# Expert-weight staging goes from two raw slots to three, with the start-up loads reordered and their semaphore split

A Trainium2 kernel in raw Bass, reviewed for correctness before it was run.

## The reference

~~~python
import numpy as np
import jax
import jax.numpy as jnp
def _softmax(x, axis=-1):
    return jax.nn.softmax(x, axis=axis)
def _gelu(x):
    return jax.nn.gelu(x, approximate=True)
def _silu(x):
    return jax.nn.silu(x)
def _sigmoid(x):
    return jax.nn.sigmoid(x)
def _layernorm(x, axis=-1, eps=1e-05):
    m = jnp.mean(x, axis=axis, keepdims=True)
    v = jnp.var(x, axis=axis, keepdims=True)
    return (x - m) / jnp.sqrt(v + eps)
def _scatter_add(tgt, idx, src, axis=0):
    return tgt.at[idx].add(src)
def _segment_sum(src, seg, n):
    return jax.ops.segment_sum(src, seg, n)
kernel_name = 'mk_adaln_attn_ffn_d1_seqx_r8_472c04'
def setup_inputs(seed: int=0):
    np.random.seed(seed)
    _w = jnp.asarray
    def _rec_inputs():
        import jax
        import jax.numpy as jnp
        _rk = jax.random.key(seed)
        x = -0.0005207 + 1.001 * jax.random.normal(jax.random.fold_in(_rk, 1), (8, 256, 128), jnp.float32)
        _lenS = 256 - jax.random.randint(jax.random.fold_in(_rk, 7), (8,), 0, max(1, 256 // 4) + 1, jnp.int32)
        _lenS2 = 256 - jax.random.randint(jax.random.fold_in(_rk, 8), (8,), 0, max(1, 256 // 4) + 1, jnp.int32)
        fside_Bx8_0 = jax.random.uniform(jax.random.fold_in(_rk, 11), (8, 8), jnp.float32, 0.0, 0.556406)
        condB_sharedgateprob = jax.random.uniform(jax.random.fold_in(_rk, 12), (8,), jnp.float32, 0.0, 0.794948)
        itok_B_0_2 = jax.random.randint(jax.random.fold_in(_rk, 13), (8,), 0, 3, jnp.int32)
        return (x, fside_Bx8_0, condB_sharedgateprob, itok_B_0_2)
    x, fside_Bx8_0, condB_sharedgateprob, itok_B_0_2 = _rec_inputs()
    def _L0_cond_setup():
        import jax, jax.numpy as jnp
        import numpy as np
        E, B, S, D, F = (8, 2, 128, 128, 512)
        key = jax.random.key(seed)
        ks = jax.random.split(key, 9)
        sc_d = 1.0 / np.sqrt(D)
        sc_f = 1.0 / np.sqrt(F)
        hidden_states = jax.random.normal(ks[0], (B, S, D), dtype=jnp.float32)
        gating_probs = jax.nn.softmax(jax.random.normal(ks[1], (B, E), dtype=jnp.float32), axis=-1)
        shared_gate_prob = jax.nn.sigmoid(jax.random.normal(ks[2], (B, 1), dtype=jnp.float32))
        Wg = jax.random.normal(ks[3], (E, D, F), dtype=jnp.float32) * sc_d
        Wu = jax.random.normal(ks[4], (E, D, F), dtype=jnp.float32) * sc_d
        Wd = jax.random.normal(ks[5], (E, F, D), dtype=jnp.float32) * sc_f
        Sg = jax.random.normal(ks[6], (D, F), dtype=jnp.float32) * sc_d
        Su = jax.random.normal(ks[7], (D, F), dtype=jnp.float32) * sc_d
        Sd = jax.random.normal(ks[8], (F, D), dtype=jnp.float32) * sc_f
        return {'hidden_states': hidden_states, 'gating_probs': gating_probs, 'shared_gate_prob': shared_gate_prob, 'Wg': Wg, 'Wu': Wu, 'Wd': Wd, 'Sg': Sg, 'Su': Su, 'Sd': Sd}
    _L0_cond_all = _L0_cond_setup()
    _L0_cond_in = {k: v for k, v in _L0_cond_all.items() if k in ('Wg', 'Wu', 'Wd', 'Sg', 'Su', 'Sd')}
    del _L0_cond_all
    def _L0_attn_setup():
        import jax, jax.numpy as jnp
        import numpy as np
        D_MODEL = 128
        NUM_HEADS = 16
        HEAD_DIM = D_MODEL // NUM_HEADS
        LN_EPS = 0.001
        key = jax.random.key(seed)
        ks = jax.random.split(key, 10)
        B, T = (2, 256)
        s = 1.0 / np.sqrt(D_MODEL)
        return {'x': jax.random.normal(ks[0], (B, T, D_MODEL), dtype=jnp.float32), 'Wq': jax.random.normal(ks[1], (D_MODEL, D_MODEL), dtype=jnp.float32) * s, 'Wk': jax.random.normal(ks[2], (D_MODEL, D_MODEL), dtype=jnp.float32) * s, 'Wv': jax.random.normal(ks[3], (D_MODEL, D_MODEL), dtype=jnp.float32) * s, 'Wg': jax.random.normal(ks[4], (D_MODEL, D_MODEL), dtype=jnp.float32) * s, 'bg': jnp.zeros((D_MODEL,), dtype=jnp.float32), 'Wo': jax.random.normal(ks[5], (D_MODEL, D_MODEL), dtype=jnp.float32) * s, 'bo': jnp.zeros((D_MODEL,), dtype=jnp.float32), 'ln_gamma': jnp.ones((D_MODEL,), dtype=jnp.float32), 'ln_beta': jnp.zeros((D_MODEL,), dtype=jnp.float32)}
    _L0_attn_all = _L0_attn_setup()
    _L0_attn_in = {k: v for k, v in _L0_attn_all.items() if k in ('Wq', 'Wk', 'Wv', 'Wg', 'bg', 'Wo', 'bo', 'ln_gamma', 'ln_beta')}
    del _L0_attn_all
    def _L0_cond2_setup():
        import jax, jax.numpy as jnp
        import numpy as np
        NEG_INF = -1e+30
        key = jax.random.key(seed)
        k1, k2, k3, k4, k5 = jax.random.split(key, 5)
        B, S, D, A = (16, 128, 128, 32)
        hidden = jax.random.normal(k1, (B, S, D), dtype=jnp.float32)
        W1 = jax.random.normal(k2, (D, A), dtype=jnp.float32) / np.sqrt(D)
        b1 = jax.random.normal(k3, (A,), dtype=jnp.float32) * 0.01
        v = jax.random.normal(k4, (A,), dtype=jnp.float32) / np.sqrt(A)
        prompt_type_ids = jax.random.randint(k5, (B,), 0, 3, dtype=jnp.int32)
        return {'hidden': hidden, 'W1': W1, 'b1': b1, 'v': v, 'prompt_type_ids': prompt_type_ids}
    _L0_cond2_all = _L0_cond2_setup()
    _L0_cond2_in = {k: v for k, v in _L0_cond2_all.items() if k in ('W1', 'b1', 'v')}
    del _L0_cond2_all
    def _L0_ffn_setup():
        import jax, jax.numpy as jnp
        import numpy as np
        H = 16
        E = 8
        EPS = 1e-05
        def _layernorm(x, g, b):
            mu = jnp.mean(x, axis=-1, keepdims=True)
            var = jnp.mean(jnp.square(x - mu), axis=-1, keepdims=True)
            return (x - mu) * jax.lax.rsqrt(var + EPS) * g + b
        key = jax.random.key(seed)
        T, B, C = (128, 8, 128)
        ks = jax.random.split(key, 12)
        s = 0.02
        return {'x': jax.random.normal(ks[0], (T, B, C), jnp.float32), 'in_proj_w': jax.random.normal(ks[1], (3 * C, C), jnp.float32) * s, 'in_proj_b': jnp.zeros((3 * C,), jnp.float32), 'out_w': jax.random.normal(ks[2], (C, C), jnp.float32) * s, 'out_b': jnp.zeros((C,), jnp.float32), 'ln1_g': jnp.ones((C,), jnp.float32), 'ln1_b': jnp.zeros((C,), jnp.float32), 'router_w': jax.random.normal(ks[3], (E, C), jnp.float32) * s, 'router_b': jnp.zeros((E,), jnp.float32), 'w1': jax.random.normal(ks[4], (E, C, C), jnp.float32) * s, 'b1': jnp.zeros((E, C), jnp.float32), 'w2': jax.random.normal(ks[5], (E, C, C), jnp.float32) * s, 'b2': jnp.zeros((E, C), jnp.float32), 'ln2_g': jnp.ones((C,), jnp.float32), 'ln2_b': jnp.zeros((C,), jnp.float32)}
    _L0_ffn_all = _L0_ffn_setup()
    _L0_ffn_in = {k: v for k, v in _L0_ffn_all.items() if k in ('in_proj_w', 'in_proj_b', 'out_w', 'out_b', 'ln1_g', 'ln1_b', 'router_w', 'router_b', 'w1', 'b1', 'w2', 'b2', 'ln2_g', 'ln2_b')}
    del _L0_ffn_all
    return {'x': x, 'fside_Bx8_0': fside_Bx8_0, 'condB_sharedgateprob': condB_sharedgateprob, 'itok_B_0_2': itok_B_0_2, 'L0_cond_Wg': _L0_cond_in['Wg'], 'L0_cond_Wu': _L0_cond_in['Wu'], 'L0_cond_Wd': _L0_cond_in['Wd'], 'L0_cond_Sg': _L0_cond_in['Sg'], 'L0_cond_Su': _L0_cond_in['Su'], 'L0_cond_Sd': _L0_cond_in['Sd'], 'L0_attn_Wq': _L0_attn_in['Wq'], 'L0_attn_Wk': _L0_attn_in['Wk'], 'L0_attn_Wv': _L0_attn_in['Wv'], 'L0_attn_Wg': _L0_attn_in['Wg'], 'L0_attn_bg': _L0_attn_in['bg'], 'L0_attn_Wo': _L0_attn_in['Wo'], 'L0_attn_bo': _L0_attn_in['bo'], 'L0_attn_ln_gamma': _L0_attn_in['ln_gamma'], 'L0_attn_ln_beta': _L0_attn_in['ln_beta'], 'L0_cond2_W1': _L0_cond2_in['W1'], 'L0_cond2_b1': _L0_cond2_in['b1'], 'L0_cond2_v': _L0_cond2_in['v'], 'L0_ffn_in_proj_w': _L0_ffn_in['in_proj_w'], 'L0_ffn_in_proj_b': _L0_ffn_in['in_proj_b'], 'L0_ffn_out_w': _L0_ffn_in['out_w'], 'L0_ffn_out_b': _L0_ffn_in['out_b'], 'L0_ffn_ln1_g': _L0_ffn_in['ln1_g'], 'L0_ffn_ln1_b': _L0_ffn_in['ln1_b'], 'L0_ffn_router_w': _L0_ffn_in['router_w'], 'L0_ffn_router_b': _L0_ffn_in['router_b'], 'L0_ffn_w1': _L0_ffn_in['w1'], 'L0_ffn_b1': _L0_ffn_in['b1'], 'L0_ffn_w2': _L0_ffn_in['w2'], 'L0_ffn_b2': _L0_ffn_in['b2'], 'L0_ffn_ln2_g': _L0_ffn_in['ln2_g'], 'L0_ffn_ln2_b': _L0_ffn_in['ln2_b']}
def reference(x, fside_Bx8_0, condB_sharedgateprob, itok_B_0_2, L0_cond_Wg, L0_cond_Wu, L0_cond_Wd, L0_cond_Sg, L0_cond_Su, L0_cond_Sd, L0_attn_Wq, L0_attn_Wk, L0_attn_Wv, L0_attn_Wg, L0_attn_bg, L0_attn_Wo, L0_attn_bo, L0_attn_ln_gamma, L0_attn_ln_beta, L0_cond2_W1, L0_cond2_b1, L0_cond2_v, L0_ffn_in_proj_w, L0_ffn_in_proj_b, L0_ffn_out_w, L0_ffn_out_b, L0_ffn_ln1_g, L0_ffn_ln1_b, L0_ffn_router_w, L0_ffn_router_b, L0_ffn_w1, L0_ffn_b1, L0_ffn_w2, L0_ffn_b2, L0_ffn_ln2_g, L0_ffn_ln2_b):
    import jax
    import jax.numpy as jnp
    def _L0_cond_ref(hidden_states, gating_probs, shared_gate_prob, Wg, Wu, Wd, Sg, Su, Sd):
        import jax, jax.numpy as jnp
        import numpy as np
        E, B, S, D, F = (8, 2, 128, 128, 512)
        h = hidden_states
        g = jnp.einsum('bsd,edf->ebsf', h, Wg)
        u = jnp.einsum('bsd,edf->ebsf', h, Wu)
        expert_outs = jnp.einsum('ebsf,efd->ebsd', jax.nn.silu(g) * u, Wd)
        expert_output = jnp.einsum('be,ebsd->bsd', gating_probs, expert_outs)
        shared = jnp.einsum('bsf,fd->bsd', jax.nn.silu(h @ Sg) * (h @ Su), Sd)
        sg = shared_gate_prob[:, :, None]
        return (1.0 - sg) * expert_output + sg * shared
    def _L0_attn_ref(x, Wq, Wk, Wv, Wg, bg, Wo, bo, ln_gamma, ln_beta):
        import jax, jax.numpy as jnp
        import numpy as np
        D_MODEL = 128
        NUM_HEADS = 16
        HEAD_DIM = D_MODEL // NUM_HEADS
        LN_EPS = 0.001
        B, T, D = x.shape
        H, dh = (NUM_HEADS, HEAD_DIM)
        def split_heads(z):
            return z.reshape(B, T, H, dh).transpose(0, 2, 1, 3)
        Q = split_heads(x @ Wq)
        K = split_heads(x @ Wk)
        V = split_heads(x @ Wv)
        G = jax.nn.swish(x @ Wg + bg)
        idx = jnp.arange(T, dtype=jnp.float32)
        diff = idx[:, None] - idx[None, :]
        causal = (diff >= 0).astype(jnp.float32)
        gammas = 1.0 - 2.0 ** (-5.0 - jnp.arange(H, dtype=jnp.float32))
        Dmask = gammas[:, None, None] ** jnp.maximum(diff, 0.0) * causal
        scale = float(dh) ** 0.5
        scores = jnp.einsum('bhtd,bhsd->bhts', Q, K) / scale
        ret = jnp.einsum('bhts,bhsd->bhtd', scores * Dmask[None], V)
        ret = ret.transpose(0, 2, 1, 3).reshape(B, T, D)
        mu = jnp.mean(ret, axis=-1, keepdims=True)
        var = jnp.mean(jnp.square(ret - mu), axis=-1, keepdims=True)
        ln = (ret - mu) / jnp.sqrt(var + LN_EPS) * ln_gamma + ln_beta
        return ln * G @ Wo + bo
    def _L0_cond2_ref(hidden, W1, b1, v, prompt_type_ids):
        import jax, jax.numpy as jnp
        import numpy as np
        NEG_INF = -1e+30
        B, S, D = hidden.shape
        attn_in = jnp.tanh(jnp.einsum('bsd,da->bsa', hidden, W1) + b1)
        scores = jnp.einsum('bsa,a->bs', attn_in, v)
        idx = jnp.arange(S)
        j = idx[:, None]
        l = idx[None, :]
        prefix_m = l <= j
        postfix_m = l >= j
        cloze_m = l != j
        pt = prompt_type_ids[:, None, None]
        mask = jnp.where(pt == 0, prefix_m[None], jnp.where(pt == 1, postfix_m[None], cloze_m[None]))
        masked_scores = jnp.where(mask, scores[:, None, :], NEG_INF)
        p = jax.nn.softmax(masked_scores, axis=-1)
        cnt = jnp.sum(mask, axis=-1).astype(hidden.dtype)
        pooled = jnp.einsum('bjl,bld->bjd', p, hidden) / cnt[..., None]
        return pooled
    def _L0_ffn_ref(x, in_proj_w, in_proj_b, out_w, out_b, ln1_g, ln1_b, router_w, router_b, w1, b1, w2, b2, ln2_g, ln2_b):
        import jax, jax.numpy as jnp
        import numpy as np
        H = 16
        E = 8
        EPS = 1e-05
        def _layernorm(x, g, b):
            mu = jnp.mean(x, axis=-1, keepdims=True)
            var = jnp.mean(jnp.square(x - mu), axis=-1, keepdims=True)
            return (x - mu) * jax.lax.rsqrt(var + EPS) * g + b
        T, B, C = x.shape
        D = C // H
        qkv = x @ in_proj_w.T + in_proj_b
        q, k, v = jnp.split(qkv, 3, axis=-1)
        q = q.reshape(T, B, H, D)
        k = k.reshape(T, B, H, D)
        v = v.reshape(T, B, H, D)
        scale = 1.0 / np.sqrt(D).astype(np.float32)
        scores = jnp.einsum('tbhd,sbhd->bhts', q, k) * scale
        attn = jax.nn.softmax(scores, axis=-1)
        ctx = jnp.einsum('bhts,sbhd->tbhd', attn, v).reshape(T, B, C)
        attn_out = ctx @ out_w.T + out_b
        h = _layernorm(x + attn_out, ln1_g, ln1_b)
        flat = h.reshape(-1, C)
        logits = flat @ router_w.T + router_b
        probs = jax.nn.softmax(logits, axis=-1)
        _, top_i = jax.lax.top_k(probs, 2)
        assign = jnp.max(top_i, axis=-1)
        out = jnp.zeros_like(flat)
        for e in range(E):
            he = jax.nn.gelu(flat @ w1[e].T + b1[e], approximate=False)
            oe = he @ w2[e].T + b2[e]
            out = jnp.where((assign == e)[:, None], oe, out)
        moe_out = out.reshape(T, B, C)
        return _layernorm(h + moe_out, ln2_g, ln2_b)
    x = x + _L0_attn_ref(_L0_cond_ref(x, fside_Bx8_0, condB_sharedgateprob[:, None], L0_cond_Wg, L0_cond_Wu, L0_cond_Wd, L0_cond_Sg, L0_cond_Su, L0_cond_Sd), L0_attn_Wq, L0_attn_Wk, L0_attn_Wv, L0_attn_Wg, L0_attn_bg, L0_attn_Wo, L0_attn_bo, L0_attn_ln_gamma, L0_attn_ln_beta)
    x = x + _L0_ffn_ref(_L0_cond2_ref(x, L0_cond2_W1, L0_cond2_b1, L0_cond2_v, itok_B_0_2), L0_ffn_in_proj_w, L0_ffn_in_proj_b, L0_ffn_out_w, L0_ffn_out_b, L0_ffn_ln1_g, L0_ffn_ln1_b, L0_ffn_router_w, L0_ffn_router_b, L0_ffn_w1, L0_ffn_b1, L0_ffn_w2, L0_ffn_b2, L0_ffn_ln2_g, L0_ffn_ln2_b)
    return x
_drawn_inputs = setup_inputs
def setup_inputs(seed=0):
    import zlib
    import numpy as np
    out = dict(_drawn_inputs(seed))
    spreads = {'L0_attn_bg': (0.0, 0.1),
     'L0_attn_bo': (0.0, 0.1),
     'L0_attn_ln_gamma': (1.0, 0.2),
     'L0_attn_ln_beta': (0.0, 0.44),
     'L0_ffn_in_proj_b': (0.0, 0.1),
     'L0_ffn_out_b': (0.0, 0.1),
     'L0_ffn_ln1_g': (1.0, 0.2),
     'L0_ffn_ln1_b': (0.0, 0.1),
     'L0_ffn_router_b': (0.0, 0.316),
     'L0_ffn_b1': (0.0, 0.8),
     'L0_ffn_b2': (0.0, 0.1),
     'L0_ffn_ln2_g': (1.0, 0.2),
     'L0_ffn_ln2_b': (0.0, 0.1)}
    factors = {'L0_cond2_b1': 8.0, 'L0_ffn_in_proj_w': 7.963, 'L0_ffn_w1': 3.104}
    for name, (base, spread) in spreads.items():
        noise = np.random.default_rng([zlib.crc32(name.encode()), seed]).standard_normal(out[name].shape)
        drawn = base * np.exp(spread * noise) if base else spread * noise
        out[name] = jnp.asarray(drawn.astype(out[name].dtype))
    for name, factor in factors.items():
        out[name] = (out[name] * factor).astype(out[name].dtype)
    return out
~~~

## The kernel before

This version passed the check below.

Parts that the change does not touch are left out, as marked.

~~~python
from contextlib import ExitStack
import numpy as np
import concourse.bass as bass
from concourse import mybir
ALU = mybir.AluOpType
ACT = mybir.ActivationFunctionType
AX = mybir.AxisListType
F32 = mybir.dt.float32
F32R = mybir.dt.float32r
BF16 = mybir.dt.bfloat16
I32 = mybir.dt.int32
U16 = mybir.dt.uint16
P = 128
B = 8
T = 256
JT = T // P
F = 512
NE = 9
UNITS = 2 * NE
H = 16
DH = P // H
E = 8
A = 32
QKV = 3 * P
GROUPS = 4
GT = 4
GC = GT * P
NEWTON = 3
RSTEPS = 3 + 3 * NEWTON
RET_EPS = 1e-3
LN_EPS = 1e-5
HEAD_SCALE = float(DH) ** -0.5
BIG = 1e30
MAGIC = 1597463007.0
WQ, WK, WV, WGATE, WO, WPOOL, WIN, WOUT, WROUTE, WEND = np.cumsum([0, P, P, P, P, P, A, QKV, P, E]).tolist()
C_BG, C_BO, C_GAMMA, C_BETA, C_G1, C_BT1, C_B1 = range(7)
R_INB, R_OUTB, R_G1, R_B1, R_G2, R_B2, R_RB, R_END = np.cumsum([0, QKV, P, P, P, P, P, E]).tolist()
K_DECAY, K_CNT, K_IDX, K_TRI, K_END = np.cumsum([0, 2 * T, 3 * JT, E, E * E]).tolist()
def build(nc, xT, experts, proj, moe_w1, moe_w2, cols, small, rows, moe_b2, fside, prob, itok,
          spread, gather, ident_in, masks, consts, big, out):
    qkvp_dram = nc.dram_tensor("qkvp_scratch", (P, B, JT, QKV + P), F32, kind="Internal").ap()
    x2_dram = nc.dram_tensor("x2_scratch", (P, B, T), F32, kind="Internal").ap()
    with ExitStack() as ctx:
        names = set()
        def sem(name):
            return ctx.enter_context(nc.semaphore(name))
        def bank(name):
            return ctx.enter_context(nc.psum_tensor(name, [P, 512], F32))
        place = {"at": (nc.sbuf_base + 63) // 64 * 64}
        def sb(name, cols_, dt=F32):
# ... lines 51 to 54 left out
            place["at"] += (size + 63) // 64 * 64
            return t
        ident = sb("ident", P)
        row_bc = sb("row_bc", R_END)
        col = sb("col", C_B1 + E)
        const = sb("const", K_END)
        projw = sb("projw", WEND)
        weights_at = place["at"]
        w_hi = sb("w_hi", NE * 3 * F, F32R)
        w_lo = sb("w_lo", NE * 3 * F, F32R)
        weights_end = place["at"]
        raw_at = place["at"]
        w_raw = sb("w_raw", 2 * 3 * F)
        raw_end = place["at"]
        place["at"] = raw_at
# ... lines 70 to 75 left out
        place["at"] = raw_end
        x_sb = sb("x_sb", (B + 1) * T)
        x_hi = sb("x_hi", 2 * T, F32R)
        x_lo = sb("x_lo", 2 * T, F32R)
# ... lines 80 to 91 left out
        mean_col = sb("mean_col", 1)
        coef = sb("coef", B * NE)
        cnt = sb("cnt", B * JT)
        fs_bc = sb("fs_bc", B * E)
        pr_bc = sb("pr_bc", B)
        it_bc = sb("it_bc", B, I32)
        itf = sb("itf", B)
# ... lines 99 to 127 left out
        stage = sb("stage", JT * (QKV + P))
        nw = sb("nw", 8 * JT)
        nwi = sb("nwi", 2 * JT, I32)
        mxn = sb("mxn", JT)
        ssum = sb("ssum", JT)
        cnt_now = sb("cnt_now", JT)
        rn = sb("rn", 2 * JT)
        chain_end = place["at"]
        assert chain_end <= nc.sbuf_usable_end, (chain_end, nc.sbuf_usable_end)
        place["at"] = products_at
        qs_hi = sb("qs_hi", DH * T, F32R)
        assert place["at"] <= products_end
        place["at"] = chain_at
        spread_raw = sb("spread_raw", DH * P)
        gather_raw = sb("gather_raw", DH * P)
        assert place["at"] <= chain_end
        W = QKV + P
        place["at"] = weights_at
        att = [sb(f"att{j}", B * W) for j in range(JT)]
        x2_all = sb("x2_all", B * T)
        w1_raw = sb("w1_raw", E * P)
        w1_hi = sb("w1_hi", E * P, F32R)
        w1_lo = sb("w1_lo", E * P, F32R)
        w2_sb = sb("w2_sb", E * P)
        b2_sb = sb("b2_sb", P)
        big_b = sb("big_b", E * P, BF16)
        ring_dve = sb("ring_dve", 2 * B * P)
        ring_pool = sb("ring_pool", 2 * B * P)
        sc = sb("sc", JT * B * P)
        smx = sb("smx", GROUPS * GT * H)
        ssm = sb("ssm", GROUPS * GT * H)
# ... lines 159 to 179 left out
        hT = sb("hT", 2 * GC)
        hT_hi = sb("hT_hi", 2 * GC, F32R)
        hT_lo = sb("hT_lo", 2 * GC, F32R)
        he = sb("he", 2 * GC)
        zf = sb("zf", 2 * GC)
        ohT = sb("ohT", 2 * GC)
        ohT_b = sb("ohT_b", 2 * GC, BF16)
        assert place["at"] <= small_at, (place["at"], small_at)
        pg = [bank("pg0"), bank("pg1")]
        pu = [bank("pu0"), bank("pu1")]
        acc = bank("acc")
        r0, r1, r2 = bank("r0"), bank("r1"), bank("r2")
        ld_x0, ld_x, ld_small, ld_proj, ld_const, ld_masks, ld_spread = (
            sem(n) for n in ("ld_x0", "ld_x", "ld_small", "ld_proj", "ld_const", "ld_masks", "ld_spread"))
        ld_gate0, ld_up0, gate0_hi = sem("ld_gate0"), sem("ld_up0"), sem("gate0_hi")
        ld_w = [sem(f"ld_w{i}") for i in range(NE)]
        w_hi_done, w_lo_done, w_lo_pool, wd_hi_done, wd_lo_pool = (
            sem(n) for n in ("w_hi_done", "w_lo_done", "w_lo_pool", "wd_hi_done", "wd_lo_pool"))
        x_hi_done, x_lo_done = sem("x_hi_done"), sem("x_lo_done")
        p_hi_done, p_lo_done, spread_done = sem("p_hi_done"), sem("p_lo_done"), sem("spread_done")
        setup_step, setup_dve_step, kinds_done, route_gt = (
            sem(n) for n in ("setup_step", "setup_dve_step", "kinds_done", "route_gt"))
        g_ready, u_ready, silu_done, h_done = sem("g_ready"), sem("u_ready"), sem("silu_done"), sem("h_done")
        hi_done, lo_done, down_done = sem("hi_done"), sem("lo_done"), sem("down_done")
        cond_hi, cond_lo, kvqg_ready = sem("cond_hi"), sem("cond_lo"), sem("kvqg_ready")
        v_hi_done, v_lo_done, k_done, q_done, gate_done = (
            sem(n) for n in ("v_hi_done", "v_lo_done", "k_done", "q_done", "gate_done"))
        gammaT_done, betaT_done, scaled_done = sem("gammaT_done"), sem("betaT_done"), sem("scaled_done")
        vb_ready, kv_done, state_done, qs_done = sem("vb_ready"), sem("kv_done"), sem("state_done"), sem("qs_done")
        ld_gather, gather_done, qs_hi_done, qs_lo_pool, qs_lo_dve = (
            sem(n) for n in ("ld_gather", "gather_done", "qs_hi_done", "qs_lo_pool", "qs_lo_dve"))
        cen_ready, cen_done, sq_done, var_ready = sem("cen_ready"), sem("cen_done"), sem("sq_done"), sem("var_ready")
        rstd_step, bc_ready, ln_step, wo_ready = sem("rstd_step"), sem("bc_ready"), sem("ln_step"), sem("wo_ready")
# ... lines 213 to 225 left out
        atT_ready, ctx_done, proj_ready, y_done = sem("atT_ready"), sem("ctx_done"), sem("proj_ready"), sem("y_done")
        stat_step, dev1_done, normal1_done, normal1_dve, h_step, hT_ready, hT_done, hT_hi_done, hT_lo_done = (
            sem(n) for n in ("stat_step", "dev1_done", "normal1_done", "normal1_dve", "h_step", "hT_ready", "hT_done",
                             "hT_hi_done", "hT_lo_done"))
        logit_ready, route_step, onehot_done = sem("logit_ready"), sem("route_step"), sem("onehot_done")
        ohT_ready, ohT_done, fpre_ready, gelu_done = (
            sem(n) for n in ("ohT_ready", "ohT_done", "fpre_ready", "gelu_done"))
        he_used, z_done, dev2_done, normal2_done, normal2_dve, base_done, fin_step, fin_done, last_step, last_done = (
            sem(n) for n in ("he_used", "z_done", "dev2_done", "normal2_done", "normal2_dve", "base_done", "fin_step", "fin_done",
                             "last_step", "last_done"))
        out_sent = [sem(f"out_sent{i}") for i in range(2)]
        block = ctx.enter_context(nc.Block())
        def w_part(tile, e, kind, c):
            at = (e * 3 + kind) * F + c * P
            return tile[:, at:at + P]
        def split_matmul(pe, dst, l_hi, l_lo, m_hi, m_lo, start, stop):
            pe.matmul(dst, l_hi, m_hi, start=start, stop=False)
            pe.matmul(dst, l_hi, m_lo, start=False, stop=False)
            return pe.matmul(dst, l_lo, m_hi, start=False, stop=stop)
        def att3(j):
            return att[j][:, :].rearrange("p (b c) -> p b c", c=W)
        def sc4(j):
            return sc[:, j * B * P:(j + 1) * B * P].rearrange("p (t s h) -> p t s h", s=B, h=H)
        def slot_of(ring, k):
            return ring[:, (k % 2) * B * P:(k % 2 + 1) * B * P]
        LAST = B - 1
        EARLY_DVE = {7: [(0, 0), (0, 1)], 13: [(0, 5)], 15: [(0, 6)], 16: [(1, 0)]}
        POOL_SCORES = [(0, 2), (0, 3), (0, 4), (1, 1), (1, 3), (1, None), (1, LAST), (1, 6), (1, 5)]
        def pool_scores_before(g):
            own = range(GT * (g % 2), GT * (g % 2) + GT)
            return max([i + 1 for i, (j, t) in enumerate(POOL_SCORES) if j == g // 2 and (t is None or t in own)],
                       default=0)
        POOL_VALUES = [[3], [1, 3], [1, 3], [1, 3]]
        sums_until = {}
        BETWEEN = {(0, 0): [("turn_values", 1)], (0, 1): [("project", 1)], (0, 4): [("turn_h", 1)],
# ... lines 261 to 265 left out
        LATE_EXP = {(0, 1): 2, (0, 7): 3}
        def ahead(g):
            return g + 1 < GROUPS and ("turn_onehot", g + 1) not in BETWEEN.get((g, E - 1), [])
        NORMAL_Z = {(3, 1): 0, (3, 4): 1, (3, 7): 2}
        HIGH_DVE = (13, 14)
        def score_products(eng, slot, j, t, done):
# ... lines 272 to 275 left out
            else:
                in0, in1 = att3(j)[:, 0:keys, P:2 * P], att3(j)[:, t, 0:P]
            eng.tensor_tensor(out3, in0, in1.unsqueeze(1).broadcast_to((P, keys, P)), ALU.mult).then_inc(done, 1)
        def scores_at(j, t):
            if t is None:
                return sc4(j)[:, 0:LAST, LAST, :]
            return sc4(j)[:, t, 0:(B if t == LAST else LAST), :]
        def wait_for_qk(eng, j, t):
            if t is None or t == LAST:
# ... lines 285 to 288 left out
            c = slice(m * 512, m * 512 + 512)
            eng.tensor_tensor(qs_lo[:, c], state[:, c], qs_hi[:, c].bitcast(F32),
                              ALU.subtract).then_inc(done, 1)
        def x2_part(g):
            b0 = GT * (g % 2)
            return x2_all[:, :].rearrange("p (b j c) -> p b j c", b=B, c=P)[:, b0:b0 + GT, g // 2, :]
        def value_products(eng, slot, g, i, done):
            j, t = g // 2, GT * (g % 2) + i
            eng.tensor_tensor(slot.rearrange("p (s h d) -> p s h d", h=H, d=DH),
                              att3(j)[:, :, 2 * P:3 * P].rearrange("p s (h d) -> p s h d", d=DH),
                              sc4(j)[:, t].unsqueeze(3).broadcast_to((P, B, H, DH)), ALU.mult).then_inc(done, 1)
        @block.sync
        def _(sp):
            sp.dma_start(x_sb[:, 0:T], xT[:, 0:T]).then_inc(ld_x0, 16)
            def load_expert(e):
                if e >= 2:
                    sp.wait_ge(w_lo_done, e - 1)
                    sp.wait_ge(wd_lo_pool, e - 1)
                at = (e % 2) * 3 * F
                sp.dma_start(w_raw[:, at:at + 3 * F], experts[e]).then_inc(ld_w[e], 16)
            for kind, done in enumerate((ld_gate0, ld_up0, ld_w[0])):
                sp.dma_start(w_raw[:, kind * F:(kind + 1) * F], experts[0, :, kind * F:(kind + 1) * F]).then_inc(done, 16)
            sp.dma_start(fs_bc[:, :], fside.broadcast_to((P, B * E))).then_inc(ld_small, 16)
            sp.dma_start(pr_bc[:, :], prob.broadcast_to((P, B))).then_inc(ld_small, 16)
            sp.dma_start(it_bc[:, :], itok.broadcast_to((P, B))).then_inc(ld_small, 16)
            sp.dma_start(col[:, :], cols).then_inc(ld_small, 16)
            sp.dma_start(const[:, :], consts).then_inc(ld_small, 16)
            sp.dma_start(small_sb[0:A, :], small).then_inc(ld_small, 16)
            load_expert(1)
            sp.dma_start(x_sb[:, T:B * T], xT[:, T:B * T]).then_inc(ld_x, 16)
            sp.dma_start(x_sb[:, B * T:(B + 1) * T], xT[:, 0:T]).then_inc(ld_x, 16)
            sp.dma_start(projw[:, :], proj).then_inc(ld_proj, 16)
            load_expert(2)
            sp.dma_start(masks_sb[:, :].bitcast(U16), masks).then_inc(ld_masks, 16)
            sp.dma_start(spread_raw[:, :], spread).then_inc(ld_spread, 16)
            load_expert(3)
            sp.dma_start(gather_raw[:, :], gather).then_inc(ld_gather, 16)
            sp.dma_start(ident[:, :], ident_in).then_inc(ld_const, 16)
            sp.dma_start(row_bc[:, :], rows.broadcast_to((P, R_END))).then_inc(ld_const, 16)
            for e in range(4, NE):
                load_expert(e)
            def store_batch(pb):
                row = slice(pb, pb + 1)
                sp.wait_ge(x2n_done, pb + 1)
                sp.dma_start(x2_dram[:, row, :], x2n[:, :].unsqueeze(1)).then_inc(x2n_sent, 16)
                sp.wait_ge(pooled_done, 2 * pb + 2)
                sp.wait_ge(qkv_done, 2 * pb + 2)
                sp.dma_start(qkvp_dram[:, row, :, :],
                             stage[:, :].rearrange("p (j c) -> p j c", j=JT).unsqueeze(1)).then_inc(qkv_sent, 16)
                sp.wait_ge(qkv_sent, 16 * pb + 16)
            for pb in range(B - 1):
                store_batch(pb)
            sp.wait_ge(down_done, B * UNITS)
            for j in range(JT):
                sp.dma_start(att[j][:, 0:LAST * W].rearrange("p (b c) -> p b c", c=W),
# ... lines 344 to 353 left out
                    sp.wait_ge(fin_done, g + 1)
                else:
                    sp.wait_ge(last_done, GT)
                sp.dma_start(out[b0:b0 + GT, j * P:(j + 1) * P, :].rearrange("b p c -> p b c"),
                             zf[:, (g % 2) * GC:(g % 2 + 1) * GC].rearrange("p (b c) -> p b c", c=P))\
                    .then_inc(out_sent[g % 2], 16)
            for i in range(2):
                sp.wait_ge(out_sent[i], 16 * GROUPS // 2)
        @block.gpsimd
        def _(pool):
            nc.gpsimd.memset(ones[:, :], 1.0).then_inc(setup_step, 1)
            nc.gpsimd.memset(mean_col[:, :], 1.0 / P).then_inc(setup_step, 1)
            for e in range(NE):
                for kind, hi_ready, done in ((1, w_hi_done, w_lo_pool), (2, wd_hi_done, wd_lo_pool)):
                    pool.wait_ge(hi_ready, e + 1)
                    a, s = (e * 3 + kind) * F, (e % 2 * 3 + kind) * F
                    nc.gpsimd.tensor_tensor(w_lo[:, a:a + F], w_raw[:, s:s + F],
                                            w_hi[:, a:a + F].bitcast(F32), ALU.subtract).then_inc(done, 1)
            def query_states(pb):
                pool.wait_ge(q_done, pb + 1)
                for m in range(4):
                    pool.wait_ge(state_done, 4 * pb + m + 1)
                    s = state[:, m * 512:m * 512 + 512].rearrange("p (a t) -> p a t", a=2)
                    nc.gpsimd.tensor_tensor(s, s, qT[:, :].unsqueeze(1).broadcast_to((P, 2, T)),
                                            ALU.mult).then_inc(qs_done, 1)
                    if m in (0, 3):
                        product_low(nc.gpsimd, pool, pb, m, qs_lo_pool)
            def scale_norm(pb):
                pool.wait_ge(cen_done, pb + 1)
                pool.wait_ge(gammaT_done, pb + 1)
                nc.gpsimd.tensor_tensor(scaledT[:, :], cenT[:, :], gammaT[:, :], ALU.mult).then_inc(scaled_done, 1)
            def mask_of(pb):
                step = mask_step_of(pb)
                for k, kind in enumerate((sel_u, sel_l, sel_d)):
                    part = mask_now if k == 0 else mask_part
                    step(nc.gpsimd.tensor_tensor(part[:, :], masks_sb[:, k * JT * T:(k + 1) * JT * T],
                                                 kind[:, bass.ds(pb, 1)].broadcast_to((P, JT * T)), ALU.mult))
                    if k == 1:
                        step(nc.gpsimd.tensor_tensor(mask_now[:, :], mask_now[:, :], mask_part[:, :], ALU.add))
                nc.gpsimd.tensor_tensor(mask_now[:, :], mask_now[:, :], mask_part[:, :],
                                        ALU.add).then_inc(mask_now_done, 1)
            def mask_step_of(pb):
                k = [0]
                def step(ins):
                    k[0] += 1
                    ins.then_inc(mask_step, 1)
                    pool.wait_ge(mask_step, pb * 4 + k[0])
                return step
            pool.wait_ge(ld_masks, 16)
            pool.wait_ge(kinds_done, 1)
# ... lines 404 to 409 left out
            def halve(out_ap, a, b_, done):
                pool.wait_ge(tree_pool, halved[0])
                nc.gpsimd.tensor_tensor(out_ap, a, b_, ALU.add).then_inc(done, 1)
                if done is tree_pool:
                    halved[0] += 1
            def free_slot():
                slot = slot_of(ring_pool, used[0])
                used[0] += 1
                return slot
            def scores(i):
                j, t = POOL_SCORES[i]
# ... lines 421 to 423 left out
                slot = free_slot()
                score_products(nc.gpsimd, slot, j, t, tree_pool)
                halved[0] += 1
                n = B if t == LAST else LAST
# ... lines 428 to 432 left out
            def residual(g):
                j, b0 = g // 2, GT * (g % 2)
                pool.wait_ge(pooled_done, JT * B if g % 2 else JT * LAST)
                pool.wait_ge(ld_att[j], 16)
                nc.gpsimd.tensor_tensor(resid[:, g * GC:(g + 1) * GC].rearrange("p (b c) -> p b c", c=P),
                                        att3(j)[:, b0:b0 + GT, QKV:W],
                                        row_bc[:, R_OUTB:R_OUTB + P].unsqueeze(1).broadcast_to((P, GT, P)),
                                        ALU.add).then_inc(resid_done, 1)
            def values(g):
# ... lines 442 to 445 left out
                for k, i in enumerate(POOL_VALUES[g]):
# ... lines 447 to 449 left out
                    slot = free_slot()
                    value_products(nc.gpsimd, slot, g, i, tree_pool)
                    halved[0] += 1
                    halve(slot[:, 0:4 * P], slot[:, 0:4 * P], slot[:, 4 * P:8 * P], tree_pool)
# ... lines 454 to 456 left out
            def rows4(buf, g):
                return buf[:, g * GC:(g + 1) * GC].rearrange("p (b c) -> p b c", c=P)
            def row4(at):
                return row_bc[:, at:at + P].unsqueeze(1).broadcast_to((P, GT, P))
            def scale_h(g):
                pool.wait_ge(hT_ready, g + 1)
                nc.gpsimd.tensor_tensor(rows4(hn, g), rows4(hn, g), row4(R_G1), ALU.mult).then_inc(h_step, 1)
                pool.wait_ge(h_step, 2 * g + 1)
                nc.gpsimd.tensor_tensor(rows4(hn, g), rows4(hn, g), row4(R_B1), ALU.add).then_inc(h_step, 1)
            def base(g):
                pool.wait_ge(ld_x2, 16)
                pool.wait_ge(x2_kept, 1)
                x4 = x2_part(g)
                nc.gpsimd.tensor_tensor(x4, x4, row4(R_B2), ALU.add).then_inc(base_done, 1)
            def finish(g):
                z3 = rows4(zf, g % 2)
                pool.wait_ge(normal2_done, GT // 2 * (g + 1))
                pool.wait_ge(normal2_dve, GT // 2 * (g + 1))
                nc.gpsimd.tensor_tensor(z3, z3, row4(R_G2), ALU.mult).then_inc(fin_step, 1)
                pool.wait_ge(fin_step, g + 1)
                pool.wait_ge(base_done, g + 1)
                nc.gpsimd.tensor_tensor(z3, z3, x2_part(g), ALU.add).then_inc(fin_done, 1)
            scored = 0
            for i in range(4):
                scores(i)
            scored = 4
            pool.wait_ge(w1_hi_done, 1)
            nc.gpsimd.tensor_tensor(w1_lo[:, :], w1_raw[:, :], w1_hi[:, :].bitcast(F32), ALU.subtract).then_inc(w1_lo_done, 1)
            residual(0)
            values(0)
# ... lines 487 to 499 left out
            pool.wait_ge(x2n_done, B)
            nc.gpsimd.tensor_copy(x2_all[:, LAST * T:B * T], x2n[:, :]).then_inc(x2_kept, 1)
            scale_h(1)
            for g in range(GROUPS):
                base(g)
            scale_h(2)
            values(3)
            finish(0)
            scale_h(3)
            finish(1)
            finish(2)
        @block.scalar
        def _(act):
            def split_first():
                act.wait_ge(ld_gate0, 16)
                nc.scalar.activation(w_hi[:, 0:F], w_raw[:, 0:F], ACT.Copy).then_inc(gate0_hi, 1)
                act.wait_ge(ld_up0, 16)
                nc.scalar.activation(w_hi[:, F:2 * F], w_raw[:, F:2 * F], ACT.Copy).then_inc(w_hi_done, 1)
            def split_weights(e):
                act.wait_ge(ld_w[e], 16)
                s = (e % 2) * 3 * F
                nc.scalar.activation(w_hi[:, e * 3 * F:(e * 3 + 2) * F], w_raw[:, s:s + 2 * F],
                                     ACT.Copy).then_inc(w_hi_done, 1)
            def split_x(b):
                nc.scalar.activation(x_hi[:, bass.ds(b % 2 * T, T)], x_sb[:, bass.ds(b * T, T)],
                                     ACT.Copy).then_inc(x_hi_done, 1)
            def h_high(done, m):
                act.wait_ge(h_done, done + m + 1)
                if not (isinstance(done, int) and done + m < 2):
                    act.wait_ge(down_done, done + m - 1)
                s = (m % 2) * 2 * T
                nc.scalar.activation(h_hi[:, s:s + 2 * T], hidden[:, s:s + 2 * T], ACT.Copy).then_inc(hi_done, 1)
            def product_high(pb, m):
                act.wait_ge(qs_done, 4 * pb + m + 1)
                c = slice(m * 512, m * 512 + 512)
                nc.scalar.activation(qs_hi[:, c], state[:, c], ACT.Copy).then_inc(qs_hi_done, 1)
            def exponentials(pb):
# ... lines 537 to 581 left out
            def batch(b, first=False, last=False):
                for n in range(UNITS):
# ... lines 584 to 588 left out
                    if not last:
# ... lines 590 to 594 left out
                        if n == 12:
                            if first:
                                act.wait_ge(ld_x, 32)
                            split_x(b + 1)
                    if n == 6 and not first:
# ... lines 600 to 606 left out
                    if first:
                        if n % 2 == 0 and n // 2 + 1 < NE:
                            split_weights(n // 2 + 1)
                        if n == 5:
                            act.wait_ge(ld_proj, 16)
                            nc.scalar.activation(p_hi[:, :], projw[:, 0:4 * P], ACT.Copy).then_inc(p_hi_done, 1)
                        if n == 13:
                            act.wait_ge(ld_gather, 16)
                            nc.scalar.activation(gather_r[:, :], gather_raw[:, :], ACT.Copy).then_inc(gather_done, 1)
                        if n == 11:
                            act.wait_ge(ld_spread, 16)
                            nc.scalar.activation(spread_r[:, :], spread_raw[:, :], ACT.Copy).then_inc(spread_done, 1)
            act.wait_ge(ld_x0, 16)
            split_x(0)
# ... lines 621 to 690 left out
        def _(dve):
            vec = nc.vector
            count = [0]
            def step(ins):
                count[0] += 1
                ins.then_inc(setup_dve_step, 1)
                dve.wait_ge(setup_dve_step, count[0])
            def split_x(b):
                dve.wait_ge(x_hi_done, b + 1)
                vec.tensor_tensor(x_lo[:, bass.ds(b % 2 * T, T)], x_sb[:, bass.ds(b * T, T)],
                                  x_hi[:, bass.ds(b % 2 * T, T)].bitcast(F32), ALU.subtract).then_inc(x_lo_done, 1)
            def split_weights(e):
                if e == 0:
                    dve.wait_ge(gate0_hi, 1)
                else:
                    dve.wait_ge(w_hi_done, e + 1)
                a, s = e * 3 * F, (e % 2) * 3 * F
                vec.tensor_tensor(w_lo[:, a:a + F], w_raw[:, s:s + F],
                                  w_hi[:, a:a + F].bitcast(F32), ALU.subtract).then_inc(w_lo_done, 1)
                a, s = a + 2 * F, s + 2 * F
                if e == 0:
                    dve.wait_ge(ld_w[0], 16)
                vec.tensor_copy(w_hi[:, a:a + F], w_raw[:, s:s + F]).then_inc(wd_hi_done, 1)
            def setup(n):
                if n == 13:
                    step(vec.tensor_copy(itf[:, :], it_bc[:, :]))
                    step(vec.tensor_scalar(sel_u[:, :], itf[:, :], 0.0, None, ALU.is_equal))
                    step(vec.tensor_scalar(sel_l[:, :], itf[:, :], 1.0, None, ALU.is_equal))
                    step(vec.tensor_tensor(sel_d[:, :], sel_u[:, :], sel_l[:, :], ALU.add))
                if n == 14:
                    step(vec.tensor_scalar(sel_d[:, :], sel_d[:, :], -1.0, 1.0, ALU.mult, ALU.add))
                    vec.tensor_copy(itf[:, :], sel_d[:, :]).then_inc(kinds_done, 1)
                if n in (15, 16):
                    j = n - 15
                    c = cnt[:, :].rearrange("p (b j) -> p b j", j=JT)[:, :, j]
                    k = K_CNT + 3 * j
                    step(vec.tensor_scalar(c, sel_u[:, :], const[:, k:k + 1], None, ALU.mult))
                    step(vec.scalar_tensor_tensor(out=c, in0=sel_l[:, :], scalar=const[:, k + 1:k + 2], in1=c,
                                                  op0=ALU.mult, op1=ALU.add))
                    step(vec.scalar_tensor_tensor(out=c, in0=sel_d[:, :], scalar=const[:, k + 2:k + 3], in1=c,
                                                  op0=ALU.mult, op1=ALU.add))
# ... lines 732 to 734 left out
                if n == 5:
                    dve.wait_ge(p_hi_done, 1)
                    vec.tensor_tensor(p_lo[:, :], projw[:, 0:4 * P], p_hi[:, :].bitcast(F32),
                                      ALU.subtract).then_inc(p_lo_done, 1)
            def h_low(done, m):
# ... lines 740 to 748 left out
            def hidden_values(b, n):
# ... lines 750 to 752 left out
                vec.scalar_tensor_tensor(out=hidden[:, s:s + 2 * T], in0=hidden[:, s:s + 2 * T],
                                         scalar=coef[:, bass.ds(b * NE + n // 2, 1)], in1=pu[n % 2][:, :],
                                         op0=ALU.mult, op1=ALU.mult).then_inc(h_done, 1)
            def guess(steps, src, eps, w, wi, n):
# ... lines 757 to 759 left out
                steps(vec.tensor_scalar(wi[:, n:2 * n], wi[:, 0:n], -1.0, MAGIC, ALU.mult, ALU.add))
                return wi[:, n:2 * n].bitcast(F32)
            def newton(steps, g_in, w, n, times):
                v, g, a = w[:, 0:n], w[:, n:2 * n], w[:, 2 * n:3 * n]
                for _ in range(times):
# ... lines 765 to 767 left out
                    g_in = g
                return g
            def rsqrt(steps, src, eps, w, wi, n):
                return newton(steps, guess(steps, src, eps, w, wi, n), w, n, NEWTON)
            def stepper(semaphore, base):
                k = [0]
                def run(ins):
                    k[0] += 1
                    ins.then_inc(semaphore, 1)
                    dve.wait_ge(semaphore, base + k[0])
                return run
            def scan(m):
                s = (m % 2) * 2 * T
                vec.tensor_tensor_scan(state[:, m * 512:m * 512 + 512], const[:, K_DECAY:K_DECAY + 512],
                                       kv[:, s:s + 512], 0.0, ALU.mult, ALU.add).then_inc(state_done, 1)
            def outer(pb, m):
# ... lines 784 to 786 left out
                vec.tensor_tensor(kv[:, s:s + 512].rearrange("p (a t) -> p a t", a=2),
                                  src[:, :].rearrange("p (a t) -> p a t", a=2),
                                  kT[:, :].unsqueeze(1).broadcast_to((P, 2, T)), ALU.mult).then_inc(kv_done, 1)
            def gated_norm(b, pb):
                dve.wait_ge(bc_ready, b)
# ... lines 792 to 870 left out
            def free_slot():
                if made[0] >= 2:
                    dve.wait_ge(sum_dve, made[0] - 1)
                return slot_of(ring_dve, made[0])
            def sum_own(dst, src):
                made[0] += 1
# ... lines 877 to 884 left out
            def batch(b, first=False, last=False):
                for n in range(UNITS + 1):
# ... lines 887 to 910 left out
                        hidden_values(b, n)
                        if n == 12:
                            split_x(b + 1)
                    if n == 9 and not first:
                        rstd_end(b - 1)
                    if n == 11 and not first:
                        gated_norm(b, b - 1)
                    if not ahead or n == 14:
                        low_part()
                    if first and n % 2 == 0 and n // 2 + 1 < NE:
                        split_weights(n // 2 + 1)
                    if first:
                        setup(n)
            split_x(0)
            split_weights(0)
            dve.wait_ge(ld_small, 96)
            co = coef[:, :].rearrange("p (b e) -> p b e", e=NE)
            step(vec.tensor_scalar(itf[:, :], pr_bc[:, :], -1.0, 1.0, ALU.mult, ALU.add))
            step(vec.tensor_tensor(co[:, :, 0:E], fs_bc[:, :].rearrange("p (b e) -> p b e", e=E),
                                   itf[:, :].unsqueeze(2).broadcast_to((P, B, E)), ALU.mult))
            step(vec.tensor_copy(co[:, :, E:NE], pr_bc[:, :].unsqueeze(2)))
            dve.wait_ge(setup_step, 2)
            batch(0, first=True)
            dve.wait_ge(ld_const, 32)
            with dve.Fori(1, B) as b:
                batch(b)
            batch(B, last=True)
            def softmax(g):
                natural = sc4(g // 2)[:, GT * (g % 2):GT * (g % 2) + GT]
                by_head = natural.rearrange("p t s h -> p t h s")
                n = GT * H
# ... lines 942 to 947 left out
                st(vec.tensor_reduce(mx, by_head, AX.X, ALU.max))
                st(vec.tensor_tensor(natural, natural, mx.unsqueeze(2).broadcast_to((P, GT, B, H)), ALU.subtract))
                return natural, by_head, mx, sm
            def softmax_norm(g, natural, by_head, mx, sm):
                st = stepper(norm_step, 2 * g)
                dve.wait_ge(fexp_done, g + 1)
                st(vec.tensor_reduce(sm, by_head, AX.X, ALU.add))
                st(vec.reciprocal(mx, sm))
                vec.tensor_tensor(natural, natural, mx.unsqueeze(2).broadcast_to((P, GT, B, H)),
                                  ALU.mult).then_inc(p_done, 1)
            def values(g):
# ... lines 959 to 1005 left out
            def route(g):
# ... lines 1007 to 1009 left out
                st(vec.tensor_tensor(l3, r2[:, 0:GT * E].rearrange("p (t e) -> p t e", e=E),
                                     row_bc[:, R_RB:R_RB + E].unsqueeze(1).broadcast_to((P, GT, E)), ALU.add))
                other = l3.unsqueeze(2).broadcast_to((P, GT, E, E))
                own = l3.unsqueeze(3).broadcast_to((P, GT, E, E))
                gt4 = r_gt[:, :].rearrange("p (t e f) -> p t e f", e=E, f=E)
# ... lines 1015 to 1100 left out
        def _(pe):
            mmul = nc.tensor.matmul
            def gate_up(b, n, first):
# ... lines 1104 to 1108 left out
                if first and half == 0:
                    pe.wait_ge(w_lo_done, e + 1)
                xh, xl = x_hi[:, bass.ds(b % 2 * T, T)], x_lo[:, bass.ds(b % 2 * T, T)]
                for kind, dst, ready in ((0, pg[n % 2], g_ready), (1, pu[n % 2], u_ready)):
# ... lines 1113 to 1119 left out
            def down(before, b, m, first=False):
                e, half = m // 2, m % 2
                pe.wait_ge(lo_done, before + m + 1)
                if first and half == 0:
                    pe.wait_ge(wd_lo_pool, e + 1)
                if m == 0 and not isinstance(b, int):
                    pe.wait_ge(cond_lo, b)
# ... lines 1127 to 1155 left out
            def chain(n, b, pb, middle=False):
# ... lines 1157 to 1188 left out
                if n == 12 and middle:
                    pe.wait_ge(ln_step, 2 * b)
                    mmul(r0[:, 0:T], projw[:, WO:WO + P], lnT[:, :], start=True, stop=True).then_inc(wo_ready, 1)
                if n == 12 and not middle:
                    pe.wait_ge(x2_done, b)
                    for j in range(JT):
                        last = nc.tensor.transpose(r1[:, j * P:(j + 1) * P], x2T[:, j * P:(j + 1) * P], ident[:, :])
                    last.then_inc(x2t_ready, 1)
                    mmul(r2[0:A, 0:T], projw[:, WPOOL:WPOOL + A], x2T[:, :], start=True, stop=True).then_inc(pre_ready, 1)
                if n == 13:
                    pe.wait_ge(at_done, b)
# ... lines 1200 to 1235 left out
            batch(0, first=True)
            pe.wait_ge(wd_lo_pool, NE)
            pe.wait_ge(p_lo_done, 1)
            pe.wait_ge(spread_done, 1)
# ... lines 1240 to 1364 left out
def kernel(x, fside_Bx8_0, condB_sharedgateprob, itok_B_0_2, **w):
# ... lines 1366 to 1394 left out
    args = [nc.dram_tensor(k, v.shape, mybir.dt.from_np(v.dtype), kind="ExternalInput").ap()
            for k, v in arrays.items()]
    args.append(nc.dram_tensor("out", (B, T, P), F32, kind="ExternalOutput").ap())
# ... lines 1398 to 1400 left out
~~~

## The change

The kernel streams nine experts through raw fp32 staging slots before splitting each into high and low parts. The change adds a third slot, laid over the attention-chain scratch, which is idle during the first batch. Expert loads can then run one further ahead of the splits. Loads that are not needed early are moved behind the first experts, and the two small inputs behind `coef` get a semaphore of their own so that the Vector engine can start sooner.

~~~diff
--- before.py
+++ after.py
@@ -139,8 +139,9 @@
         assert place["at"] <= products_end
         place["at"] = chain_at
         spread_raw = sb("spread_raw", DH * P)
         gather_raw = sb("gather_raw", DH * P)
+        w_raw_third = sb("w_raw_third", 3 * F)
         assert place["at"] <= chain_end
         W = QKV + P
         place["at"] = weights_at
         att = [sb(f"att{j}", B * W) for j in range(JT)]
@@ -191,8 +192,9 @@
         r0, r1, r2 = bank("r0"), bank("r1"), bank("r2")
         ld_x0, ld_x, ld_small, ld_proj, ld_const, ld_masks, ld_spread = (
             sem(n) for n in ("ld_x0", "ld_x", "ld_small", "ld_proj", "ld_const", "ld_masks", "ld_spread"))
         ld_gate0, ld_up0, gate0_hi = sem("ld_gate0"), sem("ld_up0"), sem("gate0_hi")
+        ld_coef = sem("ld_coef")
         ld_w = [sem(f"ld_w{i}") for i in range(NE)]
         w_hi_done, w_lo_done, w_lo_pool, wd_hi_done, wd_lo_pool = (
             sem(n) for n in ("w_hi_done", "w_lo_done", "w_lo_pool", "wd_hi_done", "wd_lo_pool"))
         x_hi_done, x_lo_done = sem("x_hi_done"), sem("x_lo_done")
@@ -237,8 +239,12 @@
         block = ctx.enter_context(nc.Block())
         def w_part(tile, e, kind, c):
             at = (e * 3 + kind) * F + c * P
             return tile[:, at:at + P]
+        def raw_part(e, first, last):
+            if e % 3 == 2:
+                return w_raw_third[:, first * F:last * F]
+            return w_raw[:, (e % 3 * 3 + first) * F:(e % 3 * 3 + last) * F]
         def split_matmul(pe, dst, l_hi, l_lo, m_hi, m_lo, start, stop):
             pe.matmul(dst, l_hi, m_hi, start=start, stop=False)
             pe.matmul(dst, l_hi, m_lo, start=False, stop=False)
             return pe.matmul(dst, l_lo, m_hi, start=False, stop=stop)
@@ -300,33 +306,35 @@
         @block.sync
         def _(sp):
             sp.dma_start(x_sb[:, 0:T], xT[:, 0:T]).then_inc(ld_x0, 16)
             def load_expert(e):
-                if e >= 2:
-                    sp.wait_ge(w_lo_done, e - 1)
-                    sp.wait_ge(wd_lo_pool, e - 1)
-                at = (e % 2) * 3 * F
-                sp.dma_start(w_raw[:, at:at + 3 * F], experts[e]).then_inc(ld_w[e], 16)
+                if e >= 3:
+                    sp.wait_ge(w_lo_done, e - 2)
+                    sp.wait_ge(wd_lo_pool, e - 2)
+                sp.dma_start(raw_part(e, 0, 3), experts[e]).then_inc(ld_w[e], 16)
             for kind, done in enumerate((ld_gate0, ld_up0, ld_w[0])):
                 sp.dma_start(w_raw[:, kind * F:(kind + 1) * F], experts[0, :, kind * F:(kind + 1) * F]).then_inc(done, 16)
-            sp.dma_start(fs_bc[:, :], fside.broadcast_to((P, B * E))).then_inc(ld_small, 16)
-            sp.dma_start(pr_bc[:, :], prob.broadcast_to((P, B))).then_inc(ld_small, 16)
+            sp.dma_start(fs_bc[:, :], fside.broadcast_to((P, B * E))).then_inc(ld_coef, 16)
+            sp.dma_start(pr_bc[:, :], prob.broadcast_to((P, B))).then_inc(ld_coef, 16)
+            load_expert(1)
+            load_expert(2)
+            sp.dma_start(projw[:, :], proj).then_inc(ld_proj, 16)
+            load_expert(3)
+            sp.dma_start(x_sb[:, T:B * T], xT[:, T:B * T]).then_inc(ld_x, 16)
+            sp.dma_start(x_sb[:, B * T:(B + 1) * T], xT[:, 0:T]).then_inc(ld_x, 16)
+            load_expert(4)
             sp.dma_start(it_bc[:, :], itok.broadcast_to((P, B))).then_inc(ld_small, 16)
             sp.dma_start(col[:, :], cols).then_inc(ld_small, 16)
             sp.dma_start(const[:, :], consts).then_inc(ld_small, 16)
             sp.dma_start(small_sb[0:A, :], small).then_inc(ld_small, 16)
-            load_expert(1)
-            sp.dma_start(x_sb[:, T:B * T], xT[:, T:B * T]).then_inc(ld_x, 16)
-            sp.dma_start(x_sb[:, B * T:(B + 1) * T], xT[:, 0:T]).then_inc(ld_x, 16)
-            sp.dma_start(projw[:, :], proj).then_inc(ld_proj, 16)
-            load_expert(2)
+            sp.dma_start(spread_raw[:, :], spread).then_inc(ld_spread, 16)
+            load_expert(5)
+            sp.dma_start(gather_raw[:, :], gather).then_inc(ld_gather, 16)
             sp.dma_start(masks_sb[:, :].bitcast(U16), masks).then_inc(ld_masks, 16)
-            sp.dma_start(spread_raw[:, :], spread).then_inc(ld_spread, 16)
-            load_expert(3)
-            sp.dma_start(gather_raw[:, :], gather).then_inc(ld_gather, 16)
+            load_expert(6)
             sp.dma_start(ident[:, :], ident_in).then_inc(ld_const, 16)
             sp.dma_start(row_bc[:, :], rows.broadcast_to((P, R_END))).then_inc(ld_const, 16)
-            for e in range(4, NE):
+            for e in range(7, NE):
                 load_expert(e)
             def store_batch(pb):
                 row = slice(pb, pb + 1)
                 sp.wait_ge(x2n_done, pb + 1)
@@ -365,10 +373,10 @@
             nc.gpsimd.memset(mean_col[:, :], 1.0 / P).then_inc(setup_step, 1)
             for e in range(NE):
                 for kind, hi_ready, done in ((1, w_hi_done, w_lo_pool), (2, wd_hi_done, wd_lo_pool)):
                     pool.wait_ge(hi_ready, e + 1)
-                    a, s = (e * 3 + kind) * F, (e % 2 * 3 + kind) * F
-                    nc.gpsimd.tensor_tensor(w_lo[:, a:a + F], w_raw[:, s:s + F],
+                    a = (e * 3 + kind) * F
+                    nc.gpsimd.tensor_tensor(w_lo[:, a:a + F], raw_part(e, kind, kind + 1),
                                             w_hi[:, a:a + F].bitcast(F32), ALU.subtract).then_inc(done, 1)
             def query_states(pb):
                 pool.wait_ge(q_done, pb + 1)
                 for m in range(4):
@@ -516,10 +524,9 @@
                 act.wait_ge(ld_up0, 16)
                 nc.scalar.activation(w_hi[:, F:2 * F], w_raw[:, F:2 * F], ACT.Copy).then_inc(w_hi_done, 1)
             def split_weights(e):
                 act.wait_ge(ld_w[e], 16)
-                s = (e % 2) * 3 * F
-                nc.scalar.activation(w_hi[:, e * 3 * F:(e * 3 + 2) * F], w_raw[:, s:s + 2 * F],
+                nc.scalar.activation(w_hi[:, e * 3 * F:(e * 3 + 2) * F], raw_part(e, 0, 2),
                                      ACT.Copy).then_inc(w_hi_done, 1)
             def split_x(b):
                 nc.scalar.activation(x_hi[:, bass.ds(b % 2 * T, T)], x_sb[:, bass.ds(b * T, T)],
                                      ACT.Copy).then_inc(x_hi_done, 1)
@@ -703,17 +710,18 @@
                 if e == 0:
                     dve.wait_ge(gate0_hi, 1)
                 else:
                     dve.wait_ge(w_hi_done, e + 1)
-                a, s = e * 3 * F, (e % 2) * 3 * F
-                vec.tensor_tensor(w_lo[:, a:a + F], w_raw[:, s:s + F],
+                a = e * 3 * F
+                vec.tensor_tensor(w_lo[:, a:a + F], raw_part(e, 0, 1),
                                   w_hi[:, a:a + F].bitcast(F32), ALU.subtract).then_inc(w_lo_done, 1)
-                a, s = a + 2 * F, s + 2 * F
+                a += 2 * F
                 if e == 0:
                     dve.wait_ge(ld_w[0], 16)
-                vec.tensor_copy(w_hi[:, a:a + F], w_raw[:, s:s + F]).then_inc(wd_hi_done, 1)
+                vec.tensor_copy(w_hi[:, a:a + F], raw_part(e, 2, 3)).then_inc(wd_hi_done, 1)
             def setup(n):
                 if n == 13:
+                    dve.wait_ge(ld_small, 64)
                     step(vec.tensor_copy(itf[:, :], it_bc[:, :]))
                     step(vec.tensor_scalar(sel_u[:, :], itf[:, :], 0.0, None, ALU.is_equal))
                     step(vec.tensor_scalar(sel_l[:, :], itf[:, :], 1.0, None, ALU.is_equal))
                     step(vec.tensor_tensor(sel_d[:, :], sel_u[:, :], sel_l[:, :], ALU.add))
@@ -922,9 +930,9 @@
                     if first:
                         setup(n)
             split_x(0)
             split_weights(0)
-            dve.wait_ge(ld_small, 96)
+            dve.wait_ge(ld_coef, 32)
             co = coef[:, :].rearrange("p (b e) -> p b e", e=NE)
             step(vec.tensor_scalar(itf[:, :], pr_bc[:, :], -1.0, 1.0, ALU.mult, ALU.add))
             step(vec.tensor_tensor(co[:, :, 0:E], fs_bc[:, :].rearrange("p (b e) -> p b e", e=E),
                                    itf[:, :].unsqueeze(2).broadcast_to((P, B, E)), ALU.mult))
~~~

## The check

The check is the build for the chip, then a run in the instruction-level simulator with its race detector on. The run must end, and the outputs must be finite and agree with the reference within bounds. The ways it can end:

A. it passes
B. a data race: two accesses to the same memory (SBUF, PSUM or DRAM) that nothing orders, a PSUM bank conflict among them
C. a semaphore race: a wait that different increments can meet, or an increment or clear that is not ordered with a wait and can change what the wait sees
D. deadlock or hang: instructions wait on each other for ever, whether the build finds the cycle, the simulator stops, or the run times out
E. NaN or inf turns up in an output or on the way
F. wrong values: finite, but they differ from the reference by more than the check allows
G. a read of memory that was never written or still holds another tile's data, or an access out of bounds
H. the build refuses the kernel: no space, an operand or instruction that the hardware rules do not allow, or a check of the builder such as low-precision accumulation
I. the chip stops the program with an error

## The review, before the run

**Slot indexing.** `raw_part` maps `e % 3` of 0 and 1 to the two halves of `w_raw`, and 2 to `w_raw_third`. Every raw access of experts 1 to 8 now goes through it: ACT `(e, 0, 2)`, DVE `(e, 0, 1)` and `(e, 2, 3)`, Pool `(e, kind, kind + 1)`, and the DMA `(e, 0, 3)`. Expert 0 still loads in three pieces at columns 0 to 3F of `w_raw`, which equals `raw_part(0, ...)`. Widths match their `w_hi` and `w_lo` destinations.

**Slot reuse.** Expert e overwrites expert e-3. `sp.wait_ge(w_lo_done, e - 2)` and `sp.wait_ge(wd_lo_pool, e - 2)` mean expert e-3 is finished, since each semaphore rises once per expert.
- The first wait covers DVE's gate subtract.
- The second covers both Pool subtracts, because the down part follows the up part on Pool.
- Pool waited on `w_hi_done` and `wd_hi_done` for that expert, so the ACT copy and the DVE copy are covered too.

This is the old argument shifted by one.

**Deadlock on the in-order SP queue.**
- Expert 3 needs expert 0 split, which happens in the DVE prologue before the `ld_coef` wait.
- Experts 4, 5, 6, 7 and 8 need experts 1, 2, 3, 4 and 5, split at n = 0, 2, 4, 6 and 8.
- Those five are first wanted at n = 6, 8, 10, 12 and 14.
- `ld_proj` (n = 5) is queued before expert 3, and `ld_x` (n = 12) before expert 4.
- `ld_spread` (n = 11) and the small loads (n = 13) are queued before expert 5.
- `ld_gather` (n = 13) and the masks are queued before expert 6.

No wait depends on a load queued behind itself.

**Semaphore counts.** `ld_coef` receives 2 × 16 = 32, and DVE waits for 32. `ld_small` now receives 4 × 16 = 64, and DVE waits for 64 at n = 13. Both waits take the full total, so partial DMA increments cannot satisfy them. A leftover wait for 96 in an omitted line would hang; none is visible.

**Readers of the delayed loads.** `it_bc` is read at n = 13 after the wait, and `const` at n = 15 and 16. `col`, `small_sb` and the decay columns of `const` serve the attention chain, which runs from batch 1, but for DVE's read of `small_sb` at n = 17 of batch 0, which comes after the wait. That chain depends on DVE signals such as `cond_lo`, issued after n = 13, so the ordering carries over. `fs_bc` and `pr_bc` are covered by `ld_coef`.

**Least trusted place: `w_raw_third` over the chain scratch.** It occupies columns 2048 to 3584 past `chain_at`, behind `spread_raw` and `gather_raw`. Its last tenant is expert 8.
- In batch 0, PE's `down` waits `wd_lo_pool` at e + 1, which reaches 8.
- PE also waits `wd_lo_pool, NE` before the next batch.
- Chain writes fed by batch 0's `down` result therefore follow every read of the slot.

Pool's first `mask_of` is a chain task to check by itself. Its code comes after all the weight subtracts on Pool. Those waited for ACT's copy, and for DVE's copy, which follows DVE's gate subtract. If `mask_now` lies in this range, only a same-engine write after read remains to be checked. On the first load the region has no earlier user.

The residual doubt is the omitted layout. A persistent buffer inside the chain range, written in batch 0, would be overwritten. The region's name and the visible scratch at its end (`stage`, `nw`, `rn`) argue against that.

**Space and build.** The three start-up tiles need 3584 fp32 columns, guarded by `assert place["at"] <= chain_end`. `stage` alone gives 1024, and several T-wide tiles and mask tiles plausibly fill the rest. One extra semaphore should fit. The new tile's name does not repeat a visible one.

**Numerics.** Arithmetic and operand dtypes are unchanged. No new PSUM use appears.

Chances: A 81%, B 7%, C 1%, D 4%, E 1%, F 3%, G 1%, H 2%, I 0%.

Forecast: A

## The result

The version passed the check.

## Which parts matter

Each of these was run through the same check:

- the change without its part at lines 304 to 312 (from `if e >= 2:`) of the kernel before: deadlocked ("DeadlockException: Deadlock detected! / simulate(): machine quiescent with 23 timeline(s) still parked — deadlock: /   core 0 I-1110: parked on SemWait { wait: SyncWait { sync_type: semaphore, id: 110, ant_name: Some("ld_coef"), wait_mode: sem_ge_imm, wait_value: Some(32), wait_reg: None }, receive_overhead_ns: 7 }")
- the change without its part at lines 317 to 370 (from `load_expert(1)`) of the kernel before: failed with a data race ("RaceCondition: Single-core race (core 0) / WRITE(w_raw_56) without proper synchronization with prior op WRITE(w_raw_56) that updates ld_w4 to 16, but this WRITE only waited on ld_w4 >= 0. Both are SDMA packets (numbered per (queue, engine) ring, over the whole run, in the order their producers registered them): prior is packets on HWDGE queue of SP (qSPDynamicHW) engines 0,1,2,3,4,5,6,7,8,9,10,11,12,13,14,15 (#12 on engine 0); current is packets on HWDGE queue of SP (qSPDynamicHW) engines 0,1,2,3,4,5,6,7,8,9,10,11,12,13,14,15 (#17 on engine 0): same ring")
- the change without its part at lines 707 to 926 (from `a, s = e * 3 * F, (e % 2) * 3 * F`) of the kernel before: deadlocked ("DeadlockException: Deadlock detected! / simulate(): machine quiescent with 21 timeline(s) still parked — deadlock: /   core 0 I-1121: parked on SemWait { wait: SyncWait { sync_type: semaphore, id: 102, ant_name: Some("ld_small"), wait_mode: sem_ge_imm, wait_value: Some(96), wait_reg: None }, receive_overhead_ns: 7 }")

## Why

The version holds because each edit on the SP queue has its counterpart on the engines that read the data. The three runs with a part left out show half-applied versions failing.

**Semaphore split.** SP gives `ld_coef` two increments of 16, and DVE waits `dve.wait_ge(ld_coef, 32)`. The four loads left on `ld_small` give 64, and DVE waits `dve.wait_ge(ld_small, 64)` at n = 13, before it reads `it_bc`.

Two runs bear on this place, each with some slot code left old beside the semaphore lines:
- With SP's side left old, `fs_bc` and `pr_bc` raise `ld_small`, so nothing raises `ld_coef`. DVE parked on `ld_coef` at 32.
- With DVE's side left old, the prologue still asks for `ld_small` at 96, a value that four loads cannot reach. DVE parked there.

The second case has a cycle as well as a bad count:
- On DVE the order is `split_weights(0)`, the prologue wait, then `batch(0, first=True)`, which does `split_weights(1)` at n = 0.
- On SP the order is `load_expert(4)`, which waits for `w_lo_done` at 2, then the four `ld_small` loads.
- DVE raises `w_lo_done` to 2 only in `split_weights(1)`, after the prologue wait.

A prologue wait lowered to 64 would therefore also hang by this reading (not run). Moving the wait out of the prologue, to a place after `split_weights(1)`, is necessary with this load order.

**Slot reuse.** Expert e lands on expert e-3. `sp.wait_ge(w_lo_done, e - 2)` covers DVE's gate subtract. `sp.wait_ge(wd_lo_pool, e - 2)` covers Pool's later down subtract, and Pool's up subtract stands before it in the same queue. Pool's waits on `w_hi_done` and `wd_hi_done` bring in the copies by ACT and DVE. Those copies waited for the loads, so the old DMA has also landed. Waiting for `e - 3` would let load 3 start with no split required (not run).

**Load list.** The run that kept the old second half, and Pool's old slot addressing with it, issued loads 1 to 4 and then `load_expert(1)` again. Expert 4 and expert 1 share slot 1, and `load_expert(1)` has no reuse wait. The detector named an earlier write that raises `ld_w4` and noted "same ring". Counting one packet per DMA from zero, load 4 is #12 and the second load 1 is #17, as the message says. This run shows that queue order does not protect a raw slot. It does not test the `e - 2` waits.

**SP order.** Expert 3 needs the prologue split. Experts 4 to 8 need splits at n = 0, 2, 4, 6 and 8, and are wanted at n = 6, 8, 10, 12 and 14. As far as the printed lines show, the loads moved back stand behind expert loads whose waits are met by splits earlier than the first use of the moved load. For example, `ld_gather` is read at n = 13 and stands behind `load_expert(5)`, which waits for the split at n = 2.

**Third slot over chain scratch.** It lies beyond `spread_raw` and `gather_raw`, and it lives longer: its last tenant, expert 8, is split from n = 14. PE waits `pe.wait_ge(wd_lo_pool, NE)` before the later batches, which puts chain writes fed by PE's work in those batches after Pool's last read. The capacity assert `place["at"] <= chain_end` held, since the build went through.

**Not settled.** No run removes the third-slot tile. The run without lines 304 to 312 also kept the old `load_expert`, with two slots and `e - 1` waits, but it hung on `ld_coef`, so no run isolates a reuse distance. Which chain tile first writes over those columns, and on which engine, depends on lines left out above. The pass shows that those accesses were ordered, not which wait did it.

## On a chip

The pass says nothing about speed: whether loading one expert further ahead saves start-up time is not shown by anything above. The Trainium skill's page "DMA: Bandwidth & Descriptors" says that DMAs share 16 engines and that queue order does not order their writes. On a chip too, the raw slots therefore rely on the waits in the code.

## The review in hindsight

The forecast was right. The deciding steps were the semaphore counts and the walk down SP's queue. "A leftover wait for 96 in an omitted line would hang" names the failure that the run with DVE's side left old gave.

The review placed the small loads and their wait at n = 13 in its walk down SP's queue and found no deadlock, which was right. It did not say that moving the wait out of the prologue is itself needed for progress: the `ld_small` loads now stand behind `load_expert(4)`, which needs `split_weights(1)`, and DVE reaches that only after its prologue.

The review gave the third slot the least trust and ordered it through `wd_lo_pool`. That agrees with the pass, but no run isolates it. Its line that "the region's name and the visible scratch at its end" argue against a persistent buffer is a plausibility argument, not a proof.

## What to carry to other kernels

When loads are split over two semaphores, add up the increments of each and change every wait with them; a run with either side left old hung. When a load moves behind one that waits for compute, check that no engine waits for the moved load before it has issued its share of that compute. When staging slots are rotated, check the reuse wait on every load, because the detector rejected two writes of one slot, with no wait on the first between them, even on the same DMA ring.
